# A change to a kernel

A Trainium2 kernel in raw Bass. Each change is traced through the code before it is run; then its result is given, and at the end why.

## The inputs

From the reference program:

~~~python
kernel_name = 'mk_metaformer_d1_conv_nhwc256_r4_9af472'
~~~

The reference program's inputs, by name, type and shape:

~~~text
x: float32 [2, 32, 32, 64]
L0_conv_W_prep: float32 [64, 1280]
L0_conv_b_prep: float32 [1280]
L0_conv_intrinsic: float32 [8, 15, 15, 65]
L0_conv_W_fin: float32 [256, 64]
L0_conv_b_fin: float32 [64]
L0_ffn_Wr: float32 [64, 8]
L0_ffn_br: float32 [8]
L0_ffn_ln_g: float32 [8, 64]
L0_ffn_ln_b: float32 [8, 64]
L0_ffn_W1: float32 [8, 64, 256]
L0_ffn_b1: float32 [8, 256]
L0_ffn_W2: float32 [8, 256, 64]
L0_ffn_b2: float32 [8, 64]
~~~

## The kernel

This version passes the check below. Parts that the changes do not touch are left out, as marked.

~~~python
from contextlib import ExitStack
import concourse.bass as bass
from concourse import mybir
F32 = mybir.dt.float32
F32R = mybir.dt.float32r
I32 = mybir.dt.int32
BF16 = mybir.dt.bfloat16
ALU = mybir.AluOpType
ACT = mybir.ActivationFunctionType
AX = mybir.AxisListType
P = 128
C = 64
NH, HD = 8, 32
WH = 8
WT = WH * WH
NW = 32
NPAIR = NW // 2
NG = NPAIR // 4
TOK = NW * WT
SIDE = 2 * WH - 1
NREL = SIDE * SIDE
NE, HID = 8, 256
EPS_C, EPS_T, EPS_S = 1e-6, 1e-5, 1e-5
QN, Q, K_, KM, V = range(5)
LAG = 16
# ... lines 26 to 43 stand in the diff
        plan += [(u, b, r) for u, b, r in pe_steps(step)]
    return plan
# ... lines 46 to 57 stand in the diff
        s.append((("ss", (t - 2) // 4), 4, 1))
    def late(lag, *uses):
        j, r = divmod(t - lag, 4)
# ... lines 61 to 67 stand in the diff
    s += late(10, (("on", 0), 7), (("on", 1), 6)) + late(15, (("lg",), 6))
    product = [(("e", u - 1), 5 - (u - 1) % 2, 1)] if 1 <= u <= 4 * NG else []
    gates = [(("gb", u - 1), 7, 1)] if 1 <= u <= 4 * NG else []
    s += product + gates if u < 4 * NG else gates + product
    return s + late(11, (("y",), 6)) + late(6, (("st",), 6)) + late(14, (("x2",), 6)) + late(LAG + 5, (("out",), 6))
def metaformer_kernel(nc, x, W_prep, b_prep, rel, rel0, W_fin, b_fin, Wr, br, ln_g, ln_b, W1, b1,
                      W2, b2, out):
    before, at_fill, at_drain = {}, {}, {}
    fills, drains = [0] * 8, [0] * 8
    open_part = {}
    for use, bank, readers in make_plan():
        if readers == 0:
            if bank not in open_part:
                open_part[bank] = drains[bank]
            before[use] = (bank, open_part[bank])
            continue
        before[use] = (bank, open_part.pop(bank, drains[bank]))
# ... lines 85 to 87 left out
    with ExitStack() as ctx:
        sem = lambda name: ctx.enter_context(nc.semaphore(name))
        bank_filled = [sem(f"bank{b}_filled") for b in range(8)]
        bank_drained = [sem(f"bank{b}_drained") for b in range(8)]
        PS = [ctx.enter_context(nc.psum_tensor(f"PS{b}", [P, 512], F32)) for b in range(8)]
        def filled(*use):
            return bank_filled[at_fill[use][0]], at_fill[use][1]
        def drained(*use):
            return bank_drained[at_drain[use][0]], at_drain[use][1]
# ... lines 97 to 108 left out
        XR = sb("XR", [P, NPAIR, C])
        W2s = sb("W2s", [P, 16, C])
        XF = sb("XF", [P, NW, WT])
# ... lines 112 to 124 left out
        LNG = sb("LNG", [P, NE])
        LNB = sb("LNB", [P, NE])
# ... lines 127 to 129 left out
        MV = sb("MV", [P, NPAIR, 2])
        RZ = sb("RZ", [P, 3, NG, 4])
        NHALF = sb("NHALF", [P, 32])
        BNS = sb("BNS", [P, 4, 6])
# ... lines 134 to 141 left out
        late = [cursor[0]]
        TMG = sb("TMG", [P, 16, 512])
        WS = sb("WS", [C, 1024], at=sq_at)
        WT_ = sb("WT_", [P, 4, 2, 2, C], at=sq_at)
        REL = sb("REL", [P, 2, 2, NREL], at=sq_at)
        RB = sb("RB", [P, NREL], at=sq_at)
        TAM = sb("TAM", [P, SLOT, SIDE, SIDE], at=sq_at)
        BPS = sb("BPS", [P, SLOT], at=sq_at)
        VE = sb("VE", [P, NPAIR], at=sq_at)
        RS = sb("RS", [P, NPAIR], at=sq_at)
        RA = sb("RA", [P, NPAIR], at=sq_at)
        BNX = sb("BNX", [P, NPAIR, 6], at=sq_at)
        WARM = sb("WARM", [P, 1], at=sq_at)
        NB = sb("NB", [P, NPAIR], at=sq_at)
# ... lines 156 to 164 left out
        PX = sb("PX", [P, 4, NE], at=late)
        M1 = sb("M1", [P, 4], at=late)
        AR = sb("AR", [P, 4, NE], at=late)
        PG = [sb(f"PG{n}", [P, 4, NE], at=late) for n in range(2)]
# ... lines 169 to 171 left out
        PR = sb("PR", [P, 4, NE], at=late)
# ... lines 173 to 177 left out
        BV = [sb(f"BV{n}", [P, 2, 4, 2, HD + 1]) for n in range(4)]
        early, w_at = [cursor[0]], [cursor[0]]
        XN = sb("XN", [P, NPAIR, 2, C], at=early)
        TAN = sb("TAN", [P, SLOT, SIDE, SIDE], at=early)
        AT = sb("AT", [P, SLOT, C], at=early)
# ... lines 183 to 197 left out
        lnb_in = sem("lnb_in")
        b1_in = sem("b1_in")
        reln_in = sem("reln_in")
        relm_in = sem("relm_in")
        rel0_in = sem("rel0_in")
        small_in = sem("small_in")
        moved_out = sem("moved_out")
        hop_added = sem("hop_added")
        moved_in = sem("moved_in")
        w1r_in = sem("w1r_in")
        result_out = sem("result_out")
        dve_step = sem("dve_step")
# ... lines 210 to 215 stand in the diff
        rsc_ready = sem("rsc_ready")
        rz_ready = sem("rz_ready")
        bp_in = sem("bp_in")
# ... lines 219 to 225 stand in the diff
        wrr_ready = sem("wrr_ready")
        z2_ready = sem("z2_ready")
        x2hi_ready = sem("x2hi_ready")
        arg_ready = sem("arg_ready")
        tanh_ready = sem("tanh_ready")
        gates_ready = sem("gates_ready")
        gates_wide = sem("gates_wide")
# ... lines 233 to 238 left out
        def twice(x):
            return x.unsqueeze(1).to_broadcast([P, 2, C])
        block = ctx.enter_context(nc.Block())
        @block.sync
        def _(sp):
            for j in range(2):
                sp.dma_start(XR[:, 4 * j:4 * j + 4, :], x[:, 4 * j:4 * j + 4, :]).then_inc(x_in[j], 16)
            sp.dma_start(WS[:, :], W_prep[:, 0:V * 256]).then_inc(wprep_in, 16)
            sp.dma_start(REL[:, 1, :, :], rel[:, 1, :, :]).then_inc(relm_in, 16)
            sp.dma_start(REL[:, 0, :, :], rel[:, 0, :, :]).then_inc(reln_in, 16)
# ... lines 249 to 259 left out
            for tile in range(16):
                sp.wait_ge(*drained("m", tile))
                sp.dma_start(moved[P * tile:P * tile + P, :], TMG[:, tile, :]).then_inc(moved_out, 16)
            sp.wait_ge(moved_out, 16 * 16)
            rows = moved.rearrange("(i w) f -> i w f", w=NW)
            for k in range(NPAIR // 2):
# ... lines 266 to 268 left out
            sp.wait_ge(*filled("score", NPAIR // 2 - 1))
            for half in range(2):
                if half:
                    sp.wait_ge(w1l_ready, 4)
                for d in range(2):
                    sp.dma_start(W1R[d * C:d * C + C, :, :], W1[:, 4 * half:4 * half + 4, :]).then_inc(w1r_in, 16)
            for j in range(NG):
# ... lines 276 to 282 stand in the diff
            def step(ins):
                n[0] += 1
                ins.then_inc(pool_step, 1)
                pool.wait_ge(pool_step, n[0])
# ... lines 287 to 297 stand in the diff
            step(pool.memset(CEN[0:C, 0:C], -1.0 / WT))
            step(pool.memset(CEN[C:P, C:P], -1.0 / WT))
# ... lines 300 to 320 stand in the diff
            step(pool.memset(ONES2[:, :], 0.0))
            step(pool.memset(ONES2[0:C, 0:1], 1.0))
            step(pool.memset(ONES2[C:P, 1:2], 1.0))
            step(pool.memset(TRI[:, :, :], 1.0))
            pool.affine_select(out=TRI[:, :, :], in_=TRI[:, :, :], compare_op=ALU.is_gt, fill=0.0, base=0,
                               pattern=[[1, NE], [-1, NE]], channel_multiplier=0).then_inc(consts_ready, 1)
            for m, v in enumerate(BV):
                step(pool.memset(v[:, :, :, :, :], 0.0))
                step(pool.memset(v[0:C, :, :, 0, HD:HD + 1], 1.0))
                pool.memset(v[C:P, :, :, 1, HD:HD + 1], 1.0).then_inc(bv_zeroed, 1)
# ... lines 331 to 337 stand in the diff
                                ALU.add).then_inc(hop_added, 1)
            def widen(j, ep):
                if j >= 1:
                    pool.wait_ge(*filled("gb", 4 * j - 4 + ep))
                G.tensor_copy(PW[:, ep, :, :, :], PG[j % 2][:, :, 2 * ep:2 * ep + 2].unsqueeze(3)
                              .to_broadcast([P, 4, 2, C])).then_inc(gates_wide, 1)
            for t in range(NPAIR + 13):
                j, r = divmod(t - 6, 4)
                if r == 0 and 0 <= j < NG:
                    pool.wait_ge(*drained("st", j))
                    vb = VB[:, :, :, :].rearrange("p q h g -> p (q h g)")
                    step(G.tensor_scalar(vb, vb, 0.0, 1.0 / (WT - 1), ALU.max, ALU.mult))
                    step(G.tensor_scalar(vb, vb, EPS_S, None, ALU.add))
                    if j >= 1:
                        pool.wait_ge(on_ready, 4 * j)
                    G.tensor_tensor(RSC[:, :, :, :].rearrange("p q h g -> p (q h g)"), vb, NHALF[:, :],
                                    ALU.pow).then_inc(rsc_ready, 1)
                j, r = divmod(t - 16, 4)
                if r == 0 and 0 <= j < NG:
                    if j == 0:
                        pool.wait_ge(*drained("score", NPAIR - 1))
                    pool.wait_ge(gates_ready, j + 1)
                    widen(j, 0)
                j, r = divmod(t - 12, 4)
                if r == 0 and 0 <= j < NG:
# ... lines 363 to 365 left out
                    work = RZ[:, 2, j, :]
                    step(G.tensor_scalar(work, v, EPS_T, None, ALU.add))
                    G.tensor_tensor(r1, work, NHALF[:, 0:4], ALU.pow).then_inc(rz_ready, 1)
# ... lines 369 to 372 left out
                    G.tensor_tensor(r2, work, NHALF[:, 0:4], ALU.pow).then_inc(rz_ready, 1)
                    pool.wait_ge(rz_ready, 3 * j + 2)
                    G.tensor_tensor(work, work, r2, ALU.mult).then_inc(rz_ready, 1)
# ... lines 376 to 381 left out
        def _(pe):
            def begin(*use):
                bank, count = before[use]
                if count:
                    pe.wait_ge(bank_drained[bank], count)
                return PS[bank]
            def end(ins, *use):
                ins.then_inc(bank_filled[at_fill[use][0]], 1)
            def shift_bias():
                begin("b1", 0)
                begin("b1", 1)
                for e in range(4):
                    for c in range(2):
                        for r in range(2):
                            rows = slice(C * r, C * r + C)
                            m = nc.tensor.matmul(PS[4 + r][:, 2 * e + c:2 * e + c + 1],
                                                 W1E[rows, e * HID + c * P:e * HID + c * P + P],
                                                 LNB[rows, 4 * r + e:4 * r + e + 1], start=True, stop=True)
                            if (e, c) == (3, 1):
                                end(m, "b1", r)
            def weights():
# ... lines 403 to 415 stand in the diff
                for g in range(2):
                    for h in range(4):
                        rows = slice(HD * h, HD * h + HD)
                        ps = begin(kind, h) if g == 0 else PS[before[(kind, h)][0]]
                        m = nc.tensor.matmul(ps[:, g * NREL:g * NREL + NREL],
                                             WT_[rows, KM if n else QN, g, :, :].rearrange("p d c -> p (d c)"),
                                             REL[rows, n, g, :], start=True, stop=(n == 1))
                        if n == 1 and g == 1:
                            end(m, kind, h)
                    for h in range(4 if n == 0 else 0):
                        rows = slice(HD * h, HD * h + 2)
                        ps = PS[before[(kind, h)][0]]
                        m = nc.tensor.matmul(ps[:, g * NREL:g * NREL + NREL], SEL[rows, g, :], RB[rows, :],
                                             start=False, stop=True)
                        if g == 1:
                            end(m, kind, h)
            def products():
                for g in range(2):
                    for h in range(4):
                        rows = slice(HD * h, HD * h + HD)
                        ps = begin("a", h) if g == 0 else PS[4 + h]
# ... lines 437 to 440 left out
            def pattern(kind, m):
                mem = TAM if kind == "m" else TAN
                for r in range(2):
                    begin(kind, 2 * m + r)
                for u in range(4):
                    for r in range(2):
                        token = 4 * (2 * m + r) + u
                        ty, tx = divmod(token, WH)
                        rows = slice(C * r, C * r + C)
                        window = mem[rows, :, WH - 1 - ty:2 * WH - 1 - ty, WH - 1 - tx:2 * WH - 1 - tx]
                        last = nc.tensor.matmul(PS[before[(kind, 2 * m + r)][0]][32 * u:32 * u + 32, :],
                                                XF[rows, :, token], window, start=True, stop=True)
                        if u == 3:
                            end(last, kind, 2 * m + r)
            def mixed_keys(m):
                for r in range(2):
                    begin("yk", 2 * m + r)
                for a in range(2):
                    for r in range(2):
                        part, slot = divmod(2 * m + r, SLOT)
# ... lines 461 to 463 left out
                        last = nc.tensor.matmul(PS[bank][C * a:C * a + C, :], AT[rows, slot, :],
# ... lines 465 to 467 left out
            def turned(tile):
                pe.wait_ge(*drained("n", tile))
# ... lines 470 to 480 left out
            def values(t):
                for a in range(2):
                    begin("v", t + a)
                for b in range(2):
                    for g in range(2):
                        for a in range(2):
                            rows = slice(C * a, C * a + C)
                            lo = (2 * (t + a) + b) * WT
                            m = nc.tensor.matmul(PS[6 + a][C * g:C * g + C, b * P:b * P + P], XC[rows, lo:lo + WT],
# ... lines 490 to 492 left out
            def scores(t):
                for n in range(SLOT * (t // 8), SLOT * (t // 8) + SLOT):
                    pe.wait_ge(*drained("yk", n))
                for a in range(2):
                    begin("score", t + a)
                for b in range(2):
                    for g in range(2):
                        for a in range(2):
                            rows = slice(C * a, C * a + C)
                            dst = PS[a][C * g:C * g + C, :].rearrange("p (h b o) -> p h b o", h=4, b=2)[:, :, b, :]
                            m = nc.tensor.matmul(dst, XF[rows, 2 * (t + a) + b, :],
                                                 Y[rows, 4 * g:4 * g + 4, t // 2, C * b:C * b + C],
                                                 start=True, stop=True)
# ... lines 506 to 547 stand in the diff
                centred(j)
# ... lines 549 to 554 stand in the diff
            values(0)
            scores(0)
            for tile in range(16):
                turned(tile)
            def weighted(t):
                pe.wait_ge(*drained("score", t))
                pe.wait_ge(*drained("v", t))
# ... lines 562 to 585 left out
            def down(u):
                ep = u % 4
                ps = begin("e", u)
                for c in range(2):
                    pe.wait_ge(*drained("h", 4 * u + 2 * c))
                    pe.wait_ge(*drained("h", 4 * u + 2 * c + 1))
# ... lines 592 to 596 left out
            for t in range(LAG + 4 * NG + 2):
                for use, _, _ in pe_steps(t):
# ... lines 599 to 613 left out
                    elif kind == "st":
                        pe.wait_ge(*drained("ss", a))
# ... lines 616 to 629 left out
                    elif kind == "y":
                        if a == 0:
                            pe.wait_ge(small_in, 16 * N_SMALL)
                        pe.wait_ge(*drained("on", a, 1))
# ... lines 634 to 639 left out
                    elif kind == "lg":
                        if a == 0:
                            pe.wait_ge(wrr_ready, 1)
                        pe.wait_ge(*drained("x2", a))
                        ps = begin("lg", a)
                        for q in range(4):
                            lo = (4 * a + q) * P
# ... lines 647 to 656 left out
                    elif kind == "gb":
                        pe.wait_ge(gates_wide, a + 1)
# ... lines 659 to 663 left out
                    elif kind == "h":
# ... lines 665 to 667 left out
                        if a % 16 == 0:
                            pe.wait_ge(*drained("x2", a // 16))
# ... lines 670 to 672 left out
                    elif kind == "out":
                        last = a == NG - 1
                        pe.wait_ge(gate_done, 3 * a + (2 if last else 3))
                        ps = begin("out", a)
                        for src in [AC[a % 2], GM] if last else [AC[a % 2]]:
                            if src is GM:
                                pe.wait_ge(*drained("e", 4 * NG - 1))
# ... lines 680 to 687 left out
        def copy_table(engine, copy, kind, h):
            engine.wait_ge(*filled(kind, h))
            bank = before[(kind, h)][0]
            src = PS[bank][:, 0:2 * NREL].rearrange("p (g r) -> p g r", g=2)
            if kind == "tn":
                src = src[:, :, ::-1]
            if kind == "tn":
                dst = TAN[:, 2 * h:2 * h + 2, :, :].rearrange("p g y x -> p g (y x)")
            else:
                dst = TAM[:, :, :, :].rearrange("p (g h) y x -> p g h (y x)", g=2)[:, :, h, :]
            copy(dst, src).then_inc(bank_drained[bank], 1)
        def copy_moved(engine, copy, tile):
            b = before[("m", tile)][0]
            engine.wait_ge(*filled("m", tile))
            copy(TMG[:, tile, :], PS[b][:, :]).then_inc(bank_drained[b], 1)
        def store_turn(engine, copy, tile):
            b = before[("n", tile)][0]
            engine.wait_ge(*filled("n", tile))
            copy(TNT[:, tile, :], PS[b][:, :]).then_inc(bank_drained[b], 1)
        def store_keys(engine, copy, n):
            part, slot = divmod(n, SLOT)
            bank = before[("yk", n)][0]
            engine.wait_ge(*filled("yk", n))
            copy(Y[:, slot, 4 * part:4 * part + 4, :].rearrange("p k o -> p (k o)"), PS[bank][:, :])\
                .then_inc(bank_drained[bank], 1)
        @block.scalar
        def _(act):
            A = nc.scalar.activation
# ... lines 716 to 748 stand in the diff
                          PS[4 + h][:, 0:P].rearrange("p (g c) -> p g c", g=2),
# ... lines 750 to 763 stand in the diff
                else:
                    act.wait_ge(*filled("o", tv - 4))
                b = 6 + tv % 2
                act.wait_ge(*filled("v", tv))
                for g in range(2):
                    last = A(BV[tv % 4][g * C:g * C + C, :, :, g, 0:HD].rearrange("p b h d -> p (b h) d"),
                             PS[b][g * C:g * C + C, 0:256].rearrange("p (n d) -> p n d", d=HD), ACT.Copy)
                last.then_inc(bank_drained[b], 1)
# ... lines 772 to 781 stand in the diff
                ep = u % 4
                c, d = divmod(r, 2)
                col = 2 * (2 * ep + d) + c
                act.wait_ge(*filled("h", n))
                if n >= 8:
                    act.wait_ge(*filled("e", u - 2))
                b = n % 4
                A(HR[n % 8][:, :], PS[b][:, :], ACT.Gelu, bias=B1P[:, col:col + 1]).then_inc(bank_drained[b], 1)
            def high_half(t):
                j, r = divmod(t - 14, 4)
                if r == 0 and 0 <= j < NG:
                    act.wait_ge(*filled("x2", j))
                    b = before[("x2", j)][0]
                    A(X2[:, 512 * j:512 * j + 512], PS[b][:, :], ACT.Copy).then_inc(x2hi_ready, 1)
            def output_transposed(t):
                j, r = divmod(t - 10, 4)
                if r == 0 and 0 <= j < NG:
                    for half in range(2):
                        act.wait_ge(*filled("on", j, half))
                        b = before[("on", j, half)][0]
                        if half == 0 and j >= 1:
                            act.wait_ge(*filled("y", j - 1))
                        A(ONT[:, 2 * half:2 * half + 2, :, :].rearrange("p q g o -> p (q g o)"), PS[b][:, :],
                          ACT.Copy).then_inc(bank_drained[b], 1)
            def router_tanh(t):
                j, r = divmod(t - 16, 4)
                if r == 0 and 0 <= j < NG:
                    act.wait_ge(arg_ready, j + 1)
                    A(PX[:, :, :], AR[:, :, :], ACT.Tanh).then_inc(tanh_ready, 1)
            for t in range(LAG + 4 * NG + 1):
                if t < NPAIR:
                    for tv in range(t + 2, min(t + 4, NPAIR)) if t % 2 == 0 else ():
                        value_copies(tv)
                    act.wait_ge(*drained("score", t))
                    A(SQ[:, t, :], SR[t % 3][:, :], ACT.Square).then_inc(sq_ready, 1)
                if 1 <= t <= NPAIR:
# ... lines 818 to 820 left out
                    act.wait_ge(*filled("o", a))
                    A(OR[:, a % 8, :, :, :].rearrange("p h w d -> p (h w d)"), PS[2 + a % 2][:, 0:264],
                      ACT.Copy).then_inc(bank_drained[2 + a % 2], 1)
                if 5 <= t and (t - 5) % 4 == 0 and (t - 5) // 4 < NG:
                    j = (t - 5) // 4
                    if j >= 1:
                        act.wait_ge(*filled("st", j - 1))
                    act.wait_ge(*filled("ss", j))
                    A(SSB[:, :], PS[4][:, :], ACT.Copy).then_inc(bank_drained[4], 1)
# ... lines 830 to 833 left out
                for e in weight_steps(t):
                    if e % 4 == 0:
                        act.wait_ge(w1r_in, 32 * (e // 4 + 1))
                    A(W1H[:, e * HID:e * HID + HID], W1R[:, e % 4, :], ACT.Copy,
                      scale=LNG[:, e:e + 1]).then_inc(w1h_ready, 1)
                u = t - LAG
                if 0 <= u < 4 * NG:
                    if u == 0:
                        act.wait_ge(*filled("score", NPAIR - 1))
                        act.wait_ge(*drained("b1", 0))
                        act.wait_ge(*drained("b1", 1))
                    for n in range(4 * u, 4 * u + 4):
                        hidden_act(n)
                if t >= LAG:
                    output_transposed(t)
                    router_tanh(t)
                if 1 <= u <= 4 * NG:
                    if u >= 3:
                        act.wait_ge(*drained("e", u - 3))
                    act.wait_ge(*filled("gb", u - 1))
                    A(GB[(u - 1) % 2][:, :], PS[7][:, :], ACT.Copy).then_inc(bank_drained[7], 1)
                if t >= LAG:
                    high_half(t)
        @block.vector
        def _(dve):
            n = [0]
            def step(ins):
                n[0] += 1
# ... lines 862 to 873 stand in the diff
                step(last)
                for q in range(4):
                    last = V_.bn_aggr(MV[:, 4 * j + q, :], BNS[:, q, :])
                return last
            def normalise(dst, xin, root, j):
                for q in range(4):
                    last = V_.tensor_scalar(dst(q), xin(q), MV[:, 4 * j + q, 0:1], root(q), ALU.subtract, ALU.mult)
                return last
            for j in range(NG):
# ... lines 883 to 916 stand in the diff
                dve.wait_ge(*filled("xc", j))
                V_.tensor_copy(XC[:, 512 * j:512 * j + 512], PS[j][:, :]).then_inc(bank_drained[j], 1)
            dve.wait_ge(b1_in, 16)
            for r in range(2):
# ... lines 921 to 936 stand in the diff
                j, r = divmod(t - 6, 4)
                if r == 0 and 0 <= j < NG:
                    q0 = (4 * j) % 8
                    dve.wait_ge(*drained("o", 4 * j + 3))
                    sums = OR[:, q0:q0 + 4, :, :, HD].rearrange("p q h w -> p q (h w)")
                    step(V_.scalar_tensor_tensor(out=VA[:, :, :, :].rearrange("p q h w -> p q (h w)"), in0=sums,
                                                 scalar=-1.0 / WT, in1=sums, op0=ALU.mult, op1=ALU.mult))
                    if j >= 1:
                        dve.wait_ge(rsc_ready, j)
                    dve.wait_ge(*filled("st", j))
                    b = before[("st", j)][0]
                    ss = PS[b][:, :].rearrange("p (h q r) -> p q h r", h=4, q=4)[:, :, :, 0:2]
                    V_.tensor_tensor(VB[:, :, :, :], ss, VA[:, :, :, :], ALU.add).then_inc(bank_drained[b], 1)
            for t in range(LAG + 4 * NG + 3):
                u = t - LAG - 2
                if 0 <= u < 4 * NG:
                    j, ep = divmod(u, 4)
                    if ep == 0 and j >= 2:
                        dve.wait_ge(*filled("out", j - 2))
                    dve.wait_ge(*drained("gb", u))
                    dve.wait_ge(*filled("e", u))
# ... lines 958 to 963 left out
                    ins.then_inc(bank_drained[b], 1)
                    if ep and u < 4 * NG - 1:
                        dve.wait_ge(*drained("e", u))
                        V_.tensor_tensor(AC[j % 2][:, :], AC[j % 2][:, :], GM[:, :], ALU.add).then_inc(gate_done, 1)
                j, r = divmod(t - LAG - 6, 4)
                if r == 0 and 0 <= j < NG:
                    y = XR[:, 4 * j:4 * j + 4, :]
                    dve.wait_ge(*filled("out", j))
                    parts = PS[6][:, :].rearrange("p (q d c) -> p q d c", q=4, d=2)
                    step(V_.tensor_tensor(y, parts[:, :, 0, :], y, ALU.add))
                    V_.tensor_tensor(y, parts[:, :, 1, :], y, ALU.add).then_inc(bank_drained[6], 1)
                if t < NPAIR:
                    if t >= 3:
                        dve.wait_ge(*filled("o", t - 3))
                        dve.wait_ge(sq_ready, t - 2)
                    dve.wait_ge(*filled("score", t))
                    V_.tensor_tensor(SR[t % 3][:, :].rearrange("p (h b o) -> p h b o", h=4, b=2),
                                     PS[t % 2][:, :].rearrange("p (h b o) -> p h b o", h=4, b=2),
                                     SCN[:, t, :, :, :].rearrange("p b h o -> p h b o"),
                                     ALU.add).then_inc(bank_drained[t % 2], 1)
                score_variance(t)
                for e in weight_steps(t - 1):
                    dve.wait_ge(w1h_ready, e + 1)
                    cols = slice(e * HID, e * HID + HID)
                    V_.scalar_tensor_tensor(out=W1L[:, cols], in0=W1R[:, e % 4, :], scalar=LNG[:, e:e + 1],
                                            in1=W1H[:, cols].bitcast(F32), op0=ALU.mult,
                                            op1=ALU.subtract).then_inc(w1l_ready, 1)
                j, r = divmod(t - 9, 4)
                if r == 0 and 0 <= j < NG:
                    q0 = (4 * j) % 8
                    dve.wait_ge(rsc_ready, j + 1)
                    if j >= 1:
                        dve.wait_ge(*filled("on", j - 1, 0))
                        dve.wait_ge(*filled("on", j - 1, 1))
                    for q in range(4):
                        V_.tensor_tensor(ON[:, q, :, :, :].rearrange("p w h d -> p h w d"),
# ... lines 1000 to 1012 stand in the diff
                    dve.wait_ge(*filled("y", j))
                    b = before[("y", j)][0]
                    V_.tensor_tensor(x1, PS[b][:, 0:256].rearrange("p (q c) -> p q c", q=4), x1,
# ... lines 1016 to 1021 stand in the diff
                    step(normalise(lambda q: Z[:, q, :], lambda q: XR[:, 4 * j + q, :],
                                   lambda q: RZ[:, 0, j, q:q + 1], j))
                    dve.wait_ge(rz_ready, 3 * j + 2)
                    if j >= 1:
                        dve.wait_ge(*filled("x2", j - 1))
                    V_.tensor_tensor(Z2[:, :, :, :], Z[:, :, :].unsqueeze(2).to_broadcast([P, 4, 2, C]),
                                     RZ[:, 1, j, :].unsqueeze(2).unsqueeze(3).to_broadcast([P, 4, 2, C]),
                                     ALU.mult).then_inc(z2_ready, 1)
                j, r = divmod(t - 14, 4)
                if r == 0 and 0 <= j < NG:
                    dve.wait_ge(x2hi_ready, j + 1)
                    lo = X2[C:P, 512 * j:512 * j + 512]
                    b = before[("x2", j)][0]
                    V_.tensor_tensor(lo, PS[b][C:P, :], lo.bitcast(F32), ALU.subtract).then_inc(bank_drained[b], 1)
                j, r = divmod(t - 15, 4)
                if r == 0 and 0 <= j < NG:
                    dve.wait_ge(*filled("lg", j))
                    b = before[("lg", j)][0]
                    parts = PS[b][:, 0:64].rearrange("p (q k e) -> p q k e", q=4, k=2)
                    step(V_.tensor_copy(LG[:, :, :], parts[:, :, 0, :]))
                    V_.tensor_tensor(LG[:, :, :], LG[:, :, :], parts[:, :, 1, :], ALU.add)\
                        .then_inc(bank_drained[b], 1)
                    dve.wait_ge(*drained("lg", j))
# ... lines 1045 to 1100 left out
~~~

## The check

Each version is built for the chip and then run in the instruction-level simulator with its race detector on. The run must end, and the outputs must be finite and agree with the reference within bounds. A version can fail by a data race, a semaphore race, a deadlock, NaN or inf, wrong values, a read of memory that it has not written, or a refusal by the build. The simulator fills memory that was never written with NaN and refuses most reads of bytes that still belong to an earlier tile. The race detector takes semaphore waits and drains, with what follows from them, as order. Queue order serves between TensorE's matmuls and transposes, except in the row-tile case below; on another engine it does not order a compute instruction's write after an earlier compute instruction's read, whatever the distance. It also counts as data races, when nothing orders them, two engines on one PSUM bank and 32-partition quadrant, reads included; two matmuls from different row tiles of one tiling mode into one bank and quadrant; and two Pool instructions in which different Q7 cores both read or both write the same 16 partitions, the cores being counted from each operand's start partition. A wait on an engine's compute instruction covers its earlier compute instructions. Most reads of SBUF or PSUM bytes last written under another tensor's name are refused, padding included.

## Change 1, to the kernel above

~~~diff
--- before.py
+++ after.py
@@ -26,18 +26,19 @@
 SLOT = 8
 def make_plan():
     plan = [(("wt",), 6, 1)] + [(("tm", h), h, 1) for h in range(4)]
-    plan += [(("tn", h), (4, 5, 7, 6)[h], 1) for h in range(4)]
-    plan += [(("xt", j), j, 1) for j in range(NG)]
+    plan += [(("xt", j), 4 + j, 1) for j in (0, 2, 1, 3)]
     for m in range(8):
         plan += [(("m", 2 * m + r), 2 * (m % 2) + r, 1) for r in range(2)]
-        if m == 3:
+        if m == 1:
+            plan += [(("tn", h), 4 + h, 1) for h in range(4)]
+        if m == 4:
             plan += [(("a", h), 4 + h, 1) for h in range(4)]
-    for m in range(8):
-        plan += [(("n", 2 * m + r), 2 * (m % 2) + r, 1) for r in range(2)]
     for m in range(8):
         plan += [(("yk", 2 * m + r), 4 + 2 * (m % 2) + r, 1) for r in range(2)]
     plan += [(("xc", j), j, 1) for j in range(NG)]
     plan += [(("b1", r), 4 + r, 1) for r in range(2)]
+    for m in range(8):
+        plan += [(("n", 2 * m + r), 2 * (m % 2) + r, 1) for r in range(2)]
     plan += [(("v", 0), 6, 1), (("v", 1), 7, 1), (("score", 0), 0, 1), (("score", 1), 1, 1)]
     plan += [(("s", tile), 2 + tile % 4, 1) for tile in range(16)]
     for step in range(LAG + NG * 4 + 2):
@@ -46,12 +47,12 @@
 def pe_steps(t):
     s = []
     if t < NPAIR:
-        if t % 4 == 2 and t >= 6:
-            s.append((("st", (t - 6) // 4), 5, 1))
         if t % 2 == 0:
             s += [(("score", t), 0, 1), (("score", t + 1), 1, 1)] if t else []
             if t + 2 < NPAIR:
                 s += [(("v", t + 2), 6, 1), (("v", t + 3), 7, 1)]
+    if t < LAG and t % 4 == 2 and t >= 14:
+        s.append((("x2", (t - 14) // 4), 5, 1))
     if 1 <= t <= NPAIR:
         s.append((("o", t - 1), 2 + (t - 1) % 2, 1))
     if 2 <= t <= NPAIR + 1 and (t - 2) % 4 == 3:
@@ -61,7 +62,7 @@
         return [((use[0], j) + use[1:], bank, 1) for use, bank in uses] if r == 0 and 0 <= j < NG else []
     u = t - LAG
     if u < 0:
-        return s + late(10, (("on", 0), 4), (("on", 1), 7)) + late(14, (("x2",), 5)) \
+        return s + late(10, (("on", 0), 4), (("on", 1), 7)) + late(6, (("st",), 5)) \
             + late(11, (("y",), 4)) + late(15, (("lg",), 5))
     if u < 4 * NG:
         s += [(("h", 4 * u + k), k, 1) for k in range(4)]
@@ -210,6 +211,7 @@
         pool_step = sem("pool_step")
         consts_ready = sem("consts_ready")
         bps_ready = sem("bps_ready")
+        wt_ready = sem("wt_ready")
         sel_ready = sem("sel_ready")
         bv_zeroed = sem("bv_zeroed")
         mv_ready = sem("mv_ready")
@@ -219,7 +221,8 @@
         rx_ready = sem("rx_ready")
         xn_ready = sem("xn_ready")
         xn2_ready = sem("xn2_ready")
-        xn3_ready = sem("xn3_ready")
+        mvx_ready = sem("mvx_ready")
+        rs_ready = sem("rs_ready")
         sq_ready = sem("sq_ready")
         on_ready = sem("on_ready")
         wrh_ready = sem("wrh_ready")
@@ -276,7 +279,7 @@
                 sp.wait_ge(*drained("out", j))
                 sp.dma_start(out[:, 4 * j:4 * j + 4, :], XR[:, 4 * j:4 * j + 4, :]).then_inc(result_out, 16)
             sp.wait_ge(result_out, 16 * NG)
-        NDVE = 2
+        HOPS = (1, 4, 7, 10)
         @block.gpsimd
         def _(pool):
             n = [0]
@@ -287,11 +290,6 @@
             step(pool.memset(IDN[:, :], 0.0))
             pool.affine_select(out=IDN[:, :], in_=IDN[:, :], compare_op=ALU.not_equal, fill=1.0, base=0,
                                pattern=[[-1, P]], channel_multiplier=1).then_inc(consts_ready, 1)
-            for h in range(4):
-                pool.dma_start(RB[HD * h:HD * h + 2, :], rel0.rearrange("(g h) r -> h g r", g=2)[h])\
-                    .then_inc(rel0_in, 16)
-            for r in range(2):
-                pool.dma_start(LNB[C * r:C * r + C, :], ln_b).then_inc(lnb_in, 16)
             G = nc.gpsimd
             pool.wait_ge(consts_ready, 1)
             step(pool.memset(CEN[:, :], 0.0))
@@ -300,21 +298,22 @@
             pool.tensor_tensor(CEN[:, :], CEN[:, :], IDN[:, :], ALU.add).then_inc(consts_ready, 1)
             pool.wait_ge(bp_in, 16)
             G.tensor_scalar(BPS[:, :], BP[:, 0:SLOT], 1.0 / C, None, ALU.mult).then_inc(bps_ready, 1)
+            step(pool.memset(NHALF[:, :], -0.5))
             step(G.tensor_tensor(S2[:, :], IDN[:, 0:2], IDN[:, HD:HD + 2], ALU.add))
             for h in range(2, 4):
                 step(G.tensor_tensor(S2[:, :], S2[:, :], IDN[:, HD * h:HD * h + 2], ALU.add))
             G.tensor_scalar(SEL[:, :, :], S2[:, :].unsqueeze(2).to_broadcast([P, 2, P]), 1.0 / C, None,
                             ALU.mult).then_inc(sel_ready, 1)
-            step(pool.memset(NHALF[:, :], -0.5))
-            pool.wait_ge(rx_ready, 1)
-            for q in range(12, NPAIR):
-                last = G.tensor_scalar(XN[:, q, :, :], twice(XR[:, q, :]), RS[:, q:q + 1], NB[:, q:q + 1],
-                                       ALU.mult, ALU.add)
-            last.then_inc(xn3_ready, 1)
+            for part, cols in enumerate((slice(0, 12), slice(12, NPAIR))):
+                pool.wait_ge(mvx_ready, part + 1)
+                step(G.tensor_scalar(VE[:, cols], MV[:, cols, 1], 0.0, EPS_C, ALU.max, ALU.add))
+                step(G.tensor_scalar(RA[:, cols], MV[:, cols, 0], -1.0, None, ALU.mult))
+                G.tensor_tensor(RS[:, cols], VE[:, cols], NHALF[:, cols], ALU.pow).then_inc(rs_ready, 1)
+                pool.wait_ge(rs_ready, part + 1)
+                G.tensor_tensor(NB[:, cols], RA[:, cols], RS[:, cols], ALU.mult).then_inc(rx_ready, 1)
             pool.wait_ge(small_in, 16 * N_SMALL)
-            pool.wait_ge(xn_ready, NDVE)
-            pool.wait_ge(xn2_ready, 1)
-            pool.wait_ge(xn3_ready, 1)
+            pool.wait_ge(xn_ready, 3)
+            pool.wait_ge(xn2_ready, 2)
             nc.gpsimd.tensor_tensor(XR[:, :, :], XR[:, :, :], BFB[:, :].unsqueeze(1).to_broadcast([P, NPAIR, C]),
                                     ALU.add).then_inc(xb_ready, 1)
             pool.wait_ge(xb_ready, 1)
@@ -331,7 +330,7 @@
                 pool.wait_ge(bv_zeroed, m + 1)
             pool.wait_ge(moved_in, N_MOVED)
             for k in range(4):
-                tile = 4 * k + 2
+                tile = HOPS[k]
                 part = SCN[:, :, :, :, 4 * tile:4 * tile + 4].rearrange("p t b h u -> p (t b) h u")
                 pool.wait_ge(*drained("s", tile))
                 G.tensor_tensor(part, HOP[k % 2][:, :].rearrange("p (h u w) -> p w h u", h=4, u=4), part,
@@ -403,13 +402,14 @@
                 ps = begin("wt")
                 nc.tensor.matmul(ps[:, :], IDN[:, :], BPS[:, :].unsqueeze(2).to_broadcast([P, SLOT, C]),
                                  start=True, stop=False)
+                warm(7)
                 pe.wait_ge(wprep_in, 16)
                 for n_ in range(SLOT):
                     m = nc.tensor.matmul(ps[:, n_ * C:n_ * C + C], WS[:, n_ * P:n_ * P + P], CEN[0:C, 0:C],
                                          start=False, stop=(n_ == SLOT - 1))
                 end(m, "wt")
-            def warm():
-                for _ in range(8):
+            def warm(times):
+                for _ in range(times):
                     nc.tensor.matmul(PS[7][:, 0:P], IDN[:, :], IDN[:, :], start=True, stop=True)
             def table(kind):
                 n = 0 if kind == "tn" else 1
@@ -506,42 +506,44 @@
                             if b + g == 2:
                                 end(m, "score", t + a)
             pe.wait_ge(consts_ready, 1)
-            warm()
+            warm(8)
             pe.wait_ge(consts_ready, 2)
             pe.wait_ge(bps_ready, 1)
             weights()
+            warm(3)
             pe.wait_ge(relm_in, 16)
-            pe.wait_ge(*drained("wt"))
+            pe.wait_ge(wt_ready, 1)
             table("tm")
-            pe.wait_ge(reln_in, 16)
-            pe.wait_ge(rel0_in, 16 * 4)
-            pe.wait_ge(sel_ready, 1)
-            table("tn")
-            for j in range(NG):
-                if j < NDVE:
+            for j in (0, 2, 1, 3):
+                if j < 2:
                     pe.wait_ge(xn_ready, j + 1)
-                elif j == 2:
-                    pe.wait_ge(xn2_ready, 1)
                 else:
-                    pe.wait_ge(xn3_ready, 1)
+                    pe.wait_ge(xn2_ready, j - 1)
+                if j == 3:
+                    pe.wait_ge(xn_ready, 3)
                 ps = begin("xt", j)
                 for n in range(4):
                     m = nc.tensor.transpose(ps[:, n * P:n * P + P],
                                             XN[:, 4 * j + n, :, :].rearrange("p d c -> p (d c)"), IDN[:, :])
                 end(m, "xt", j)
+            for h in range(4):
+                pe.wait_ge(*drained("tm", h))
             for j in range(NG):
                 pe.wait_ge(*drained("xt", j))
             for m in range(8):
                 pattern("m", m)
-                if m == 3:
+                if m == 1:
+                    pe.wait_ge(*drained("wt"))
+                    pe.wait_ge(reln_in, 16)
+                    pe.wait_ge(rel0_in, 16 * 4)
+                    pe.wait_ge(sel_ready, 1)
+                    table("tn")
+                if m == 4:
                     products()
             for h in range(4):
                 pe.wait_ge(*drained("a", h))
             for h in range(4):
                 pe.wait_ge(*drained("tn", h))
-            pe.wait_ge(moved_out, 16 * 16)
-            for m in range(8):
-                pattern("n", m)
             for m in range(8):
                 mixed_keys(m)
             for j in range(NG):
@@ -549,6 +551,8 @@
             pe.wait_ge(w1e_in, 32)
             pe.wait_ge(lnb_in, 32)
             shift_bias()
+            for m in range(8):
+                pattern("n", m)
             pe.wait_ge(wv_in, 32)
             for j in range(NG):
                 pe.wait_ge(*drained("xc", j))
@@ -716,33 +720,40 @@
             act.dma_start(BP[:, :], b_prep).then_inc(bp_in, 16)
             for j in range(2, NG):
                 act.dma_start(XR[:, 4 * j:4 * j + 4, :], x[:, 4 * j:4 * j + 4, :]).then_inc(x_in[j], 16)
+            for h in range(4):
+                act.dma_start(RB[HD * h:HD * h + 2, :], rel0.rearrange("(g h) r -> h g r", g=2)[h])\
+                    .then_inc(rel0_in, 16)
+            for r in range(2):
+                act.dma_start(LNB[C * r:C * r + C, :], ln_b).then_inc(lnb_in, 16)
             act.wait_ge(x_in[0], 16)
             A(WARM[:, :], XR[:, 0, 0:1], ACT.Gelu)
             def act_copy(dst, src):
                 return A(dst, src, ACT.Copy)
             act.wait_ge(*filled("wt"))
-            for d in range(2):
-                last = A(WT_[:, :, :, d, :], PS[6][:, :].rearrange("p (k g c) -> p k g c", k=4, g=2), ACT.Copy)
-            last.then_inc(bank_drained[6], 1)
-            act.wait_ge(rx_ready, 1)
-            for j in range(2, 3):
-                for n in range(4 * j, 4 * j + 4):
-                    last = A(XN[:, n, :, :], twice(XR[:, n, :]), ACT.Identity,
-                             scale=RS[:, n:n + 1], bias=NB[:, n:n + 1])
+            def weight_copies(lo, hi):
+                for d in range(2):
+                    last = A(WT_[:, lo:hi, :, d, :], PS[6][:, P * lo:P * hi].rearrange("p (k g c) -> p k g c", g=2, c=C),
+                             ACT.Copy)
+                return last
+            weight_copies(KM, KM + 1).then_inc(wt_ready, 1)
+            for part, qs in enumerate(((8, 9, 10, 11), (12, 13))):
+                act.wait_ge(rx_ready, part + 1)
+                for q in qs:
+                    last = A(XN[:, q, :, :], twice(XR[:, q, :]), ACT.Identity, scale=RS[:, q:q + 1], bias=NB[:, q:q + 1])
                 last.then_inc(xn2_ready, 1)
-            for h in range(4):
+            for h in range(2):
                 copy_table(act, act_copy, "tm", h)
-            for j in (1, 3):
+            for j in (2, 3):
                 act.wait_ge(*filled("xt", j))
-                b = before[("xt", j)][0]
-                A(XF[:, 8 * j:8 * j + 8, :].rearrange("p w o -> p (w o)"), PS[b][:, :], ACT.Copy,
-                  bias=1.0).then_inc(bank_drained[b], 1)
+                A(XF[:, 8 * j:8 * j + 8, :].rearrange("p w o -> p (w o)"), PS[4 + j][:, :], ACT.Copy,
+                  bias=1.0).then_inc(bank_drained[4 + j], 1)
+            weight_copies(QN, KM).then_inc(bank_drained[6], 1)
             for tile in range(0, 16, 2):
                 copy_moved(act, act_copy, tile)
                 if tile == 2:
                     for h in range(4):
                         copy_table(act, act_copy, "tn", h)
-                if tile == 6:
+                if tile == 8:
                     for h in range(4):
                         act.wait_ge(*filled("a", h))
                         A(AT[:, :, :].rearrange("p (g h) c -> p g h c", g=2)[:, :, h, :],
@@ -750,14 +761,14 @@
                           ACT.Copy).then_inc(bank_drained[4 + h], 1)
             act.wait_ge(small_in, 16 * N_SMALL)
             A(WRR[:, 0, :], WRs[:, :], ACT.Copy).then_inc(wrh_ready, 1)
-            act.wait_ge(moved_out, 16 * 16)
-            for tile in range(0, 16, 2):
-                store_turn(act, act_copy, tile)
             for m in range(8):
                 store_keys(act, act_copy, 2 * m)
             for j in range(0, NG, 2):
                 act.wait_ge(*filled("xc", j))
                 A(XC[:, 512 * j:512 * j + 512], PS[j][:, :], ACT.Copy).then_inc(bank_drained[j], 1)
+            act.wait_ge(moved_out, 16 * 16)
+            for tile in range(0, 16, 2):
+                store_turn(act, act_copy, tile)
             def value_copies(tv):
                 if tv < 4:
                     act.wait_ge(bv_zeroed, tv + 1)
@@ -772,10 +783,10 @@
             value_copies(0)
             value_copies(1)
             for k in range(4):
-                b = before[("s", 4 * k + 2)][0]
+                b = before[("s", HOPS[k])][0]
                 if k >= 2:
                     act.wait_ge(hop_added, k - 1)
-                act.wait_ge(*filled("s", 4 * k + 2))
+                act.wait_ge(*filled("s", HOPS[k]))
                 A(HOP[k % 2][:, :], PS[b][:, :], ACT.Copy).then_inc(bank_drained[b], 1)
             def hidden_act(n):
                 u, r = divmod(n, 4)
@@ -862,12 +873,6 @@
                 ins.then_inc(dve_step, 1)
                 dve.wait_ge(dve_step, n[0])
             V_ = nc.vector
-            def inverse_root(y, v, work):
-                step(V_.tensor_scalar(y.bitcast(I32), v.bitcast(I32), -0.5, float(0x5F3759DF), ALU.mult, ALU.add))
-                for _ in range(3):
-                    step(V_.scalar_tensor_tensor(out=work, in0=y, scalar=-0.5, in1=y, op0=ALU.mult, op1=ALU.mult))
-                    step(V_.tensor_tensor(work, work, v, ALU.mult))
-                    step(V_.scalar_tensor_tensor(out=y, in0=work, scalar=1.5, in1=y, op0=ALU.add, op1=ALU.mult))
             def moments(xin, j):
                 for q in range(4):
                     last = V_.bn_stats(BNS[:, q, :], xin[:, q, :])
@@ -883,34 +888,28 @@
                 dve.wait_ge(x_in[j], 16)
                 for q in range(4 * j, 4 * j + 4):
                     last = V_.bn_stats(BNX[:, q, :], XR[:, q, :])
-            step(last)
-            for q in range(NPAIR):
-                last = V_.bn_aggr(MV[:, q, :], BNX[:, q, :])
-            step(last)
-            step(V_.scalar_tensor_tensor(out=VE[:, :], in0=MV[:, :, 1], scalar=EPS_C, in1=MV[:, :, 1], op0=ALU.add,
-                                         op1=ALU.max))
-            inverse_root(RS[:, :], VE[:, :], RA[:, :])
-            V_.scalar_tensor_tensor(out=NB[:, :], in0=MV[:, :, 0], scalar=-1.0, in1=RS[:, :], op0=ALU.mult,
-                                    op1=ALU.mult).then_inc(rx_ready, 1)
-            for j in range(NDVE):
+                step(last)
                 for q in range(4 * j, 4 * j + 4):
+                    last = V_.bn_aggr(MV[:, q, :], BNX[:, q, :])
+                if j >= 2:
+                    last.then_inc(mvx_ready, 1)
+            for part, qs in enumerate(((0, 1, 2, 3), (4, 5, 6, 7), (14, 15))):
+                dve.wait_ge(rs_ready, 1 if part < 2 else 2)
+                for q in qs:
                     last = V_.scalar_tensor_tensor(out=XN[:, q, :, :], in0=twice(XR[:, q, :]), scalar=MV[:, q, 0:1],
                                                    in1=RS[:, q:q + 1].unsqueeze(2).to_broadcast([P, 2, C]),
                                                    op0=ALU.subtract, op1=ALU.mult)
                 last.then_inc(xn_ready, 1)
-            for j in (0, 2):
+            for h in range(2, 4):
+                copy_table(dve, V_.tensor_copy, "tm", h)
+            for j in (0, 1):
                 dve.wait_ge(*filled("xt", j))
-                b = before[("xt", j)][0]
-                V_.tensor_scalar(XF[:, 8 * j:8 * j + 8, :].rearrange("p w o -> p (w o)"), PS[b][:, :], 1.0, None,
-                                 ALU.add)\
-                    .then_inc(bank_drained[b], 1)
+                V_.tensor_scalar(XF[:, 8 * j:8 * j + 8, :].rearrange("p w o -> p (w o)"), PS[4 + j][:, :], 1.0, None,
+                                 ALU.add).then_inc(bank_drained[4 + j], 1)
             for tile in range(1, 16, 2):
                 copy_moved(dve, V_.tensor_copy, tile)
             dve.wait_ge(wrh_ready, 1)
             V_.tensor_tensor(WRR[:, 1, :], WRs[:, :], WRR[:, 0, :].bitcast(F32), ALU.subtract).then_inc(wrr_ready, 1)
-            dve.wait_ge(moved_out, 16 * 16)
-            for tile in range(1, 16, 2):
-                store_turn(dve, V_.tensor_copy, tile)
             for m in range(8):
                 store_keys(dve, V_.tensor_copy, 2 * m + 1)
             for j in range(1, NG, 2):
@@ -921,16 +920,21 @@
                 dve.wait_ge(*filled("b1", r))
                 V_.tensor_tensor(B1P[:, 8 * r:8 * r + 8], PS[4 + r][:, 0:8], B1[:, 8 * r:8 * r + 8],
                                  ALU.add).then_inc(bank_drained[4 + r], 1)
+            dve.wait_ge(moved_out, 16 * 16)
+            for tile in range(1, 16, 2):
+                store_turn(dve, V_.tensor_copy, tile)
             dve.wait_ge(moved_in, N_MOVED)
             for tile in range(16):
-                if tile % 4 == 2:
+                if tile in HOPS:
                     continue
                 b = before[("s", tile)][0]
                 dve.wait_ge(*filled("s", tile))
                 part = SCN[:, :, :, :, 4 * tile:4 * tile + 4].rearrange("p t b h u -> p (t b) h u")
                 V_.tensor_tensor(part, PS[b][:, :].rearrange("p (h u w) -> p w h u", h=4, u=4), part,
                                  ALU.add).then_inc(bank_drained[b], 1)
+            dve.wait_ge(*drained("s", 12))
             dve.wait_ge(*drained("s", 13))
+            dve.wait_ge(*drained("s", 14))
             dve.wait_ge(*drained("s", 15))
             dve.wait_ge(hop_added, 4)
             def score_variance(t):
@@ -1000,13 +1004,6 @@
                                          OR[:, q0 + q, :, :, 0:HD],
                                          RSC[:, q, :, :].unsqueeze(3).to_broadcast([P, 4, 2, HD]),
                                          ALU.mult).then_inc(on_ready, 1)
-                j, r = divmod(t - 16, 4)
-                if r == 0 and 0 <= j < NG:
-                    dve.wait_ge(tanh_ready, j + 1)
-                    if j >= 2:
-                        dve.wait_ge(gates_wide, 4 * j - 4)
-                    V_.scalar_tensor_tensor(out=PG[j % 2][:, :, :], in0=PX[:, :, :], scalar=1.0, in1=PR[:, :, :],
-                                            op0=ALU.add, op1=ALU.mult).then_inc(gates_ready, 1)
                 j, r = divmod(t - 12, 4)
                 if r == 0 and 0 <= j < NG:
                     x1 = XR[:, 4 * j:4 * j + 4, :]
@@ -1016,6 +1013,13 @@
                                      ALU.add).then_inc(bank_drained[b], 1)
                     dve.wait_ge(*drained("y", j))
                     moments(x1, j).then_inc(mv_ready, 1)
+                j, r = divmod(t - 16, 4)
+                if r == 0 and 0 <= j < NG:
+                    dve.wait_ge(tanh_ready, j + 1)
+                    if j >= 2:
+                        dve.wait_ge(gates_wide, 4 * j - 4)
+                    V_.scalar_tensor_tensor(out=PG[j % 2][:, :, :], in0=PX[:, :, :], scalar=1.0, in1=PR[:, :, :],
+                                            op0=ALU.add, op1=ALU.mult).then_inc(gates_ready, 1)
                 j, r = divmod(t - 13, 4)
                 if r == 0 and 0 <= j < NG:
                     dve.wait_ge(rz_ready, 3 * j + 1)
~~~

### Trace

1. Hunks in order.
- Plan: "tn" moves after pattern m=1 on banks 4..7; "xt" goes to bank 4+j in order 0,2,1,3; "a" follows m=4; "n" follows "b1".
- `pe_steps`: "st" and "x2" swap places within a step, both on bank 5.
- Semaphores: `wt_ready`, `mvx_ready`, `rs_ready` are added, `xn3_ready` goes. `HOPS = (1, 4, 7, 10)`.
- Pool: the RB and LNB loads leave. VE, RA, RS, NB are computed there in two column parts. NHALF's memset moves up. The hop tiles change.
- PE: `warm(times)` on bank 7, a split wait for WT_, "xt" reordered, "tn" and the "n" patterns moved.
- ACT: RB and LNB loads; WT_ copied in two parts; XN 8..13; "tm" 0,1; XF 2,3; the turn copies later.
- DVE: statistics per x block, XN 0..7, 14, 15, "tm" 2,3, XF 0,1; the gate product moves below "y".

2. Statistics. DVE does `step(last)` after the bn_stats of each block, then bn_aggr of four columns; j=2 and j=3 raise `mvx_ready`. Is MV[:, 0:12] complete at count 1? A wait on an engine's compute instruction covers its earlier compute instructions, so blocks 0 and 1 are included. Part 2 waits for 2 and reads columns 12..15, last written by block 3.

3. Pool root. `step` orders VE and RA; NHALF was filled under `step(pool.memset(NHALF[:, :], -0.5))` earlier, 32 columns wide, and `NHALF[:, cols]` goes to 16. RS raises `rs_ready`, Pool waits `part + 1`, and NB raises `rx_ready`. All operands are SBUF tensors, which GpSimd may touch, and every name is written before its read.

4. XN fillers. DVE takes q=0..7 at `rs_ready` 1 and 14,15 at 2; ACT takes 8..11 at `rx_ready` 1 and 12,13 at 2. All 16 columns are covered once. For "xt" 0 and 1 the PE waits `xn_ready` 1 and 2; for 2 it waits `xn2_ready` 1; for 3 it waits `xn2_ready` 2 and `xn_ready` 3. The counts match their writers.

5. Warm matmuls. `warm(7)` runs inside the open "wt" group. Does its `start=True` clear that group's bits? The Trainium skill's page "PSUM — Partial Sum Buffer" says a first matmul clears the bits of the whole 2 KiB bank holding its output, and only that bank. "wt" is in bank 6 and warm writes `PS[7]`, so the sum survives. Bank 7 has no reader until "xt" 3, and that is also written by PE.

6. WT_ halves. KM=3: `PS[6][:, P * lo:P * hi]` is columns 384..511, viewed as k=1, g=2, c=64, against `WT_[:, 3:4, :, d, :]` of shape [128,1,2,64]. The shapes agree. `wt_ready` reaches 1 after d=1 and covers d=0. `table("tm")` reads only `WT_[rows, KM, ...]`, so the PE's `pe.wait_ge(wt_ready, 1)` suffices. The second half, k=0..2 on columns 0..383, raises `bank_drained[6]`; it is now the only step that drains "wt".

7. Does anything on the PE need that drain early? In the plan, `(("wt",), 6, 1)` is first. "tm" takes banks 0..3. Then "xt" 0 takes bank 4 and "xt" 2 takes bank 6. For a use with readers, `before[use] = (bank, open_part.pop(bank, drains[bank]))`. No use with 0 readers has touched bank 6, so the value is `drains[6]`. The counting lines just below are left out, but "wt" has one reader, and `drained("wt")` is met by exactly one increment, so the count after it is 1. Hence `before[("xt", 2)]` is (6, 1).

8. PE run by hand: weights fills bank 6 (filled 1); "tm" fills banks 0..3; "xt" 0 begins on bank 4 with count 0 and ends. For j=2 it waits `xn2_ready` 1, which ACT supplies. `begin("xt", 2)` then issues `pe.wait_ge(bank_drained[bank], count)`, that is `bank_drained[6]` >= 1.

9. ACT run by hand: `act.wait_ge(*filled("wt"))`; the KM copy raises `wt_ready`, not `bank_drained[6]`; XN 8..11 raise `xn2_ready` to 1, XN 12,13 to 2; `copy_table` for "tm" 0 and 1 raises `bank_drained[0]` and `[1]`. Next is `for j in (2, 3): act.wait_ge(*filled("xt", j))`. For j=2 that is `bank_filled[6]` >= 2, raised only by the PE's `end(m, "xt", 2)`. Only below the loop stands `weight_copies(QN, KM).then_inc(bank_drained[6], 1)`.

10. Can another increment free the PE? The other printed ones on `bank_drained[6]` are the XF copy of "xt" 2, behind the same ACT wait, and the "tn", "a", "yk" and value copies, whose banks are filled after "xt" 2 on the PE queue. DVE copies "tm" 2,3 (banks 2,3) and XF 0 (bank 4), then waits for "xt" 1 on bank 5, which the PE issues after "xt" 2. Pool never touches PSUM. Nothing supplies the count. PE waits for ACT's second WT_ copy, and ACT waits for PE's "xt" 2: a closed circle on every schedule.

11. Could an earlier fault come first? RB and LNB arrive by DMA on ACT's queue with the same counts, `rel0_in` 64 and `lnb_in` 32, and their readers come later. Pool's bias add into XR waits `xn_ready` 3 and `xn2_ready` 2, so all XN reads of XR are ordered before it. "tm" copies read banks 0..3 after `filled`, and the "m" patterns, which reuse them, lie beyond the stall. WT_'s two halves are disjoint. No race turns up on this stretch.

12. Later places, briefly. Tiles in HOPS are copied by ACT and skipped by DVE through `if tile in HOPS`; the last tile drained per "s" bank among DVE's (12, 13, 14, 15) is waited for. Moving "tn" behind m=1 is consistent with ACT copying it after tile 2. None of this is reached.

13. Weighing. The cycle of steps 7 to 10 is certain and is met in the prologue, before any later doubt can matter. The forecast is a deadlock at `begin("xt", 2)`, PE waiting on `bank_drained[6]` and ACT on `bank_filled[6]`.

Verdict before the run: it deadlocks (chance of passing: 3 in 100).

### Result

The version deadlocked.

~~~text
DeadlockException: Deadlock detected!
simulate(): machine quiescent with 45 timeline(s) still parked — deadlock:
  core 0 I-163: parked on SemWait { wait: SyncWait { sync_type: semaphore, id: 108, ant_name: Some("bank0_drained"), wait_mode: sem_ge_imm, wait_value: Some(2), wait_reg: None }, receive_overhead_ns: 0 }
  core 0 I-1992: parked on SemWait { wait: SyncWait { sync_type: semaphore, id: 106, ant_name: Some("bank6_filled"), wait_mode: sem_ge_imm, wait_value: Some(2), wait_reg: None }, receive_overhead_ns: 8 }
  core 0 I-2565: parked on SemWait { wait: SyncWait { sync_type: semaphore, id: 105, ant_name: Some("bank5_filled"), wait_mode: sem_ge_imm, wait_value: Some(1), wait_reg: None }, receive_overhead_ns: 7 }
[cut]
~~~

## Trying a fix

Steps 8 to 10 found it: ACT's `bank6_filled` >= 2 is "xt" 2, DVE's `bank5_filled` >= 1 is "xt" 1, SP's `bank0_drained` >= 2 is "m" 0; PE's line is cut. Step 14's "x2" before "st" on bank 5 hides another circle, mended too.

~~~diff
--- before.py
+++ after.py
@@ -52,6 +52,4 @@
             if t + 2 < NPAIR:
                 s += [(("v", t + 2), 6, 1), (("v", t + 3), 7, 1)]
-    if t < LAG and t % 4 == 2 and t >= 14:
-        s.append((("x2", (t - 14) // 4), 5, 1))
     if 1 <= t <= NPAIR:
         s.append((("o", t - 1), 2 + (t - 1) % 2, 1))
@@ -63,5 +61,5 @@
     u = t - LAG
     if u < 0:
-        return s + late(10, (("on", 0), 4), (("on", 1), 7)) + late(6, (("st",), 5)) \
+        return s + late(10, (("on", 0), 4), (("on", 1), 7)) + late(6, (("st",), 5)) + late(14, (("x2",), 5)) \
             + late(11, (("y",), 4)) + late(15, (("lg",), 5))
     if u < 4 * NG:
@@ -744,9 +742,9 @@
             for h in range(2):
                 copy_table(act, act_copy, "tm", h)
+            weight_copies(QN, KM).then_inc(bank_drained[6], 1)
             for j in (2, 3):
                 act.wait_ge(*filled("xt", j))
                 A(XF[:, 8 * j:8 * j + 8, :].rearrange("p w o -> p (w o)"), PS[4 + j][:, :], ACT.Copy,
                   bias=1.0).then_inc(bank_drained[4 + j], 1)
-            weight_copies(QN, KM).then_inc(bank_drained[6], 1)
             for tile in range(0, 16, 2):
                 copy_moved(act, act_copy, tile)
~~~

ACT now raises `bank_drained[6]` after "tm" 0 and 1, which PE fills before "xt" 2. At step 14 DVE calls `score_variance`, waiting for "st" 2, before it drains "x2" 0; with "st" first, PE can fill both, and "st" still follows "on". Counts stay matched. The main risk is the left-out DMA waits and placements, since `shift_bias` and `store_keys` now precede the "n" patterns and the `moved_out` wait. Chance of passing: 69 in 100.

The patched version passed the check.

The patched version passed, though it was not run on a chip. The patch cures the fault: ACT drains "wt" before it waits for "xt" 2. It gives up two parts of the change: the second WT_ copy no longer follows the XF copies, and "x2" no longer stands ahead of "o", "on" and "st" in step 14. Another bank for "xt" 2, such as bank 2, could have kept the first; ACT's XF copy, which names `PS[4 + j]`, would have to follow `make_plan`. No run tested the step-14 hunks alone.

## Why change 1 failed

The rule comes from the code: an increment queued behind a wait that needs it never fires. Before the change "xt" 2 stood on bank 2, so no "xt" needed the bank that "wt" held.

The second circle, read from the code and not shown by a run of its own, follows the same rule across two uses of one bank. For two uses of one bank, the PE's order of fills must agree with DVE's order of drains. Before the change "st" came ahead of "x2" in step 14, as `score_variance(t)` comes ahead of the "x2" drain on DVE.

A chip would hang too (not run); the Trainium skill's "Debugging Trainium Hangs" lists unsatisfiable semaphore waits as a cause.

The trace in hindsight. Steps 7 to 9 decided it, and the result bears them out. Step 10 is false in "The other printed ones on `bank_drained[6]` are": it leaves out later uses on bank 6, such as the DVE add after "out" with `.then_inc(bank_drained[6], 1)`. These too lie behind the stall, so the conclusion holds. Step 12 passes over the step-14 order of "x2" and "st", where the code shows a second circle. Step 7 inferred its count of 1 across the left-out counting lines; the printed fill 2 agrees with it.

To carry over. When a PSUM bank is reassigned, its fills are reordered or its drain is moved later on the reader's queue, check that no wait ahead of that drain needs the bank's next fill or work queued behind that fill.
